# A change to a kernel

A Trainium2 kernel in Tile. Each change is traced through the code before it is run; then its result is given, and at the end why.

## The inputs

From the reference program:

~~~python
kernel_name = 'mk_adaln_ffn_d2_seqx_r4_bd91c2'
~~~

The reference program's inputs, by name, type and shape:

~~~text
x: float32 [128, 64, 1024]
cond_128: float32 [128, 128]
fside_S_0: float32 [64]
L0_cond_W0: float32 [128, 128]
L0_cond_b0: float32 [128]
L0_cond_W1: float32 [128, 128]
L0_cond_b1: float32 [128]
L0_cond_W2: float32 [128, 8]
L0_cond_b2: float32 [8]
L0_cond_weight: float32 [8, 64, 64, 1]
L0_cond_bias_k: float32 [8, 64]
L0_ffn_W_base: float32 [1024, 1024]
L0_ffn_b_base: float32 [1024]
L0_ffn_W_gate: float32 [8, 1024]
L0_ffn_W_thr: float32 [1, 1024]
L0_ffn_b_thr: float32 [1]
L0_ffn_A: float32 [8, 16, 1024]
L0_ffn_B: float32 [8, 1024, 16]
L1_cond_weight: float32 [64, 16, 9]
L1_cond_c_weight: float32 [64, 128]
L1_ffn_gate_w: float32 [8, 1024]
L1_ffn_base_w: float32 [1024, 1024]
L1_ffn_base_b: float32 [1024]
L1_ffn_lora_A: float32 [8, 16, 1024]
L1_ffn_lora_B: float32 [8, 1024, 16]
~~~

## The kernel

This version passes the check below.

~~~python
import itertools
from contextlib import ExitStack
import concourse.bass as bass
import concourse.tile as tile
from concourse import mybir
from concourse.masks import make_identity
from concourse._compat import with_exitstack
F32 = mybir.dt.float32
FR = mybir.dt.float32r
BF = mybir.dt.bfloat16
U32 = mybir.dt.uint32
AF = mybir.ActivationFunctionType
ALU = mybir.AluOpType
AX = mybir.AxisListType
PSUM = bass.MemoryType.PSUM
DRAM = bass.MemoryType.DRAM
P = 128
H = 1024
KC = H // P
KH = KC // 2
NBLK = 64
NSUP = NBLK // 2
E = 8
ER = 128
NG = ER + 10
CUT = {
    "a": (290, ((NG, 0, 152), (0, 152, 442)), 0),
    "b": (292, ((0, 442, 732), (0, 732, H)), 580),
}
NR = 292
NCOL = 2 * 290 + 2 * 292
PIECE = 73
@with_exitstack
def two_layers(
    ctx: ExitStack,
    tc: tile.TileContext,
    x: bass.AP,
    chain: bass.AP,
    rows: bass.AP,
    mixi: bass.AP,
    mixw: bass.AP,
    mixb: bass.AP,
    w0a: bass.AP,
    w0b: bass.AP,
    bias0: bass.AP,
    lb0: bass.AP,
    toep: bass.AP,
    w1a: bass.AP,
    w1b: bass.AP,
    bias1: bass.AP,
    lb1: bass.AP,
    out: bass.AP,
):
    nc = tc.nc
    const = ctx.enter_context(tc.tile_pool(name="const", bufs=1))
    dram = ctx.enter_context(tc.tile_pool(name="dram", bufs=1, space=DRAM))
    wa_pool = ctx.enter_context(tc.tile_pool(name="wa", bufs=1))
    wb_pool = ctx.enter_context(tc.tile_pool(name="wb", bufs=1))
    xin = ctx.enter_context(tc.tile_pool(name="xin", bufs=2))
    half = ctx.enter_context(tc.tile_pool(name="half", bufs=1))
    small = ctx.enter_context(tc.tile_pool(name="small", bufs=2))
    res = ctx.enter_context(tc.tile_pool(name="res", bufs=2))
    ps_m = ctx.enter_context(tc.tile_pool(name="ps_m", bufs=2, space=PSUM))
    ps_c = ctx.enter_context(tc.tile_pool(name="ps_c", bufs=6, space=PSUM))
    def psm(name):
        return ps_m.tile([P, 512], F32, name=name, tag="m")
    def psc(name):
        return ps_c.tile([P, 512], F32, name=name, tag="c")
    def room(pool, tag):
        return pool.tile([P, 2, KH * CUT[tag[1]][0]], F32, name=f"room_{tag}_{next(serial)}", tag=tag)
    serial = itertools.count()
    warm = res.tile([P, 512], BF, name="warm", tag="c11", bufs=2)
    nc.vector.memset(warm, 0.0)
    scratch = const.tile([P, 2 * NCOL], F32, name="scratch", tag="lora")
    taken = 0
    def take(n):
        nonlocal taken
        taken += n
        return scratch[:, taken - n : taken]
    hot = take(1)
    nc.scalar.activation(hot, warm[:, 0:1], AF.Gelu)
    chain_sb = take(3 * P + E + 64 + 2)
    nc.sync.dma_start(out=chain_sb, in_=chain)
    rows_sb = take(E + 64)
    nc.scalar.dma_start(out=rows_sb, in_=rows[0 : E + 64].partition_broadcast(P))
    bthr_sb = const.tile([P, 1], F32, name="bthr_sb")
    nc.scalar.dma_start(out=bthr_sb, in_=rows[E + 64 :].partition_broadcast(P))
    mixi_sb = take(E * 64)
    nc.sync.dma_start(out=mixi_sb, in_=mixi)
    mixw_sb = [
        room(wb_pool, tag).rearrange("p a c -> p (a c)")[:, 0:2048].rearrange("p (q c) -> p q c", q=4)
        for tag in ("wb1", "wb2")
    ]
    for t in mixw_sb:
        nc.gpsimd.memset(t, 0.0)
    mixb_sb = take(64)
    nc.vector.memset(mixb_sb, 0.0)
    nc.sync.dma_start(out=mixb_sb[0:E], in_=mixb)
    attT = take(P)
    nc.vector.memset(attT, 0.0)
    cond_sb, cW0_sb, cW1_sb, cW2_sb, cwT_sb, cb0_sb, cb1_sb = (
        chain_sb[:, c0:c1]
        for c0, c1 in (
            (0, P), (P, 2 * P), (2 * P, 3 * P), (3 * P, 3 * P + E), (3 * P + E, 3 * P + E + 64),
            (3 * P + E + 64, 3 * P + E + 65), (3 * P + E + 65, 3 * P + E + 66),
        )
    )
    cb2_sb, fs_sb = rows_sb[:, 0:E], rows_sb[:, E : E + 64]
    ident = const.tile([P, P], F32, name="ident")
    make_identity(nc, ident)
    iota = const.tile([P, E], F32, name="iota")
    nc.gpsimd.iota(iota, pattern=[[1, E]], base=0, channel_multiplier=0, allow_small_or_imprecise_dtypes=True)
    diag = const.tile([P, 8, P], F32, name="diag", tag="toep")
    nc.gpsimd.memset(diag[:, 0:4], 0.0)
    nbthr = const.tile([P, 1], F32, name="nbthr")
    nc.vector.tensor_scalar_mul(nbthr, bthr_sb, -1.0)
    def xtile(name, slot):
        return xin.tile([P, 8 * (P + 1)], F32, name=name, tag=f"x{slot}")
    def load_x(i):
        t = xtile(f"x_{i}", i // 2 % 2)
        nc.sync.dma_start(out=t[:, 0:H], in_=x[i])
        return t[:, 0:H]
    def split(hi, lo, raw, eng=nc.vector):
        nc.scalar.copy(hi, raw)
        eng.tensor_sub(lo, raw, hi.bitcast(F32))
    class Weights:
        SUMS = {5: (0, 1), 6: (3, 5), 7: (3, 0), 4: (2, 6)}
        def __init__(self, src, layer, g):
            self.src, self.layer, self.g = src, layer, g
            self.n = CUT[g][0]
            self.pool = wa_pool if g == "a" else wb_pool
            self.w = {}
            self.raw = {}
        def __getitem__(self, p):
            return self.w[p]
        def alloc(self, p, tag=None):
            t = self.pool.tile(
                [P, 2, KH, self.n], FR, name=f"w{self.layer}{self.g}{p}", tag=f"w{self.g}{tag or p}"
            )
            self.w[p] = t[:, 0], t[:, 1]
            return t
        def view(self, r):
            return r[:, 0 : KH * self.n].rearrange("p (k c) -> p k c", k=KH)
        def load(self, p, r, eng=nc.sync):
            eng.dma_start(out=r[:, 0 : KH * self.n], in_=self.src[:, (1, 0, 3, 2).index(p)])
            self.raw[p] = self.view(r)
        def sum(self, p, r=None):
            a, b = self.SUMS[p]
            r = self.raw[a if p in (4, 6) else b] if r is None else self.view(r)
            nc.gpsimd.tensor_sub(r, self.raw[a], self.raw[b])
            self.raw[p] = r
        def split(self, p, eng=nc.vector, tag=None):
            self.alloc(p, tag)
            for k in range(0, KH, 2):
                split(*(v[:, k : k + 2] for v in (*self.w[p], self.raw[p])), eng)
    class Lora:
        def __init__(self, src, name):
            self.src, self.name = src, name
        def load(self, r, eng=nc.sync):
            self.raw = r[:, 0:NCOL]
            eng.dma_start(out=self.raw, in_=self.src)
        def split(self):
            self.alloc()
            split(self.t[:, 0], self.t[:, 1], self.raw)
        def alloc(self):
            self.t = const.tile([P, 2, NCOL], FR, name=self.name, tag="lora")
        def part(self, i):
            c = slice(i * NCOL // 4, (i + 1) * NCOL // 4)
            r = res.tile([P, NR], F32, name=f"{self.name}{i}", tag="c11", bufs=2)[:, 0 : NCOL // 4]
            nc.sync.dma_start(out=r, in_=self.src[:, c])
            split(self.t[:, 0, c], self.t[:, 1, c], r)
    class Ahead:
        def __init__(self):
            self.room = diag[:, 4:8].rearrange("p k c -> p (k c)")
            self.w = {
                (g, p): dram.tile([P, 2, KH * CUT[g][0]], F32, name=f"wd{g}{p}") for g in "ab" for p in (4, 5, 6, 7)
            }
            self.queue = []
            self.pair = 3
            self.steps = self.all()
        def slot(self, i, k=1):
            v = self.room[:, i * PIECE : (i + k) * PIECE]
            return v if k == 1 else v.rearrange("p (k c) -> p k c", k=k)
        def later(self, out, in_):
            self.queue.append((out, in_))
        def split(self, s, dst, c0, m):
            i = self.pair
            self.pair = 8 - i
            hi, lo = self.slot(i)[:, 0:m], self.slot(i + 1)[:, 0:m]
            nc.vector.tensor_copy(hi.bitcast(FR), s)
            nc.vector.tensor_sub(lo.bitcast(FR), s, hi)
            self.later(dst[:, :, c0 : c0 + m], self.slot(i, 2)[:, :, 0:m])
        def all(self):
            units = [(W, c) for W in (W1a, W1b) for c in range(0, KH * W.n, PIECE)]
            def load(i, u, q):
                if u < len(units):
                    W, c = units[u]
                    m = min(PIECE, KH * W.n - c)
                    self.later(self.slot(i)[:, 0:m], W.src[:, q, c : c + m])
            for i in range(3):
                load(i, 0, i)
            yield
            yield
            for u, (W, c) in enumerate(units):
                m = min(PIECE, KH * W.n - c)
                s0, s1, s2 = (self.slot(i)[:, 0:m] for i in range(3))
                nc.gpsimd.tensor_sub(s0, s1, s0)
                yield
                self.split(s0, self.w[W.g, 5], c, m)
                nc.gpsimd.tensor_sub(s1, s2, s1)
                nc.gpsimd.tensor_sub(s0, s2, s0)
                load(2, u, 3)
                yield
                self.split(s1, self.w[W.g, 7], c, m)
                load(1, u + 1, 1)
                yield
                self.split(s0, self.w[W.g, 6], c, m)
                nc.gpsimd.tensor_sub(s2, s2, s0)
                load(0, u + 1, 0)
                yield
                self.split(s2, self.w[W.g, 4], c, m)
                load(2, u + 1, 2)
                yield
        def step(self):
            for out_, in_ in self.queue:
                nc.scalar.dma_start(out=out_, in_=in_)
            self.queue = []
            next(self.steps, None)
        def fetch(self, W, p):
            nc.gpsimd.dma_start(out=W.alloc(p), in_=self.w[W.g, p].rearrange("p h (k c) -> p h k c", k=KH))
    def bias_row(src, name, eng=nc.scalar):
        t = const.tile([P, H], F32, name=name, tag="bias")
        eng.dma_start(out=t, in_=src.partition_broadcast(P))
        return t
    order = tc.manual_schedule()
    order.__enter__()
    def spin(name, n):
        t = psc(name)
        for _ in range(n):
            nc.tensor.matmul(t, lhsT=warm[:, 0:P], rhs=warm, start=True, stop=True)
    W0a = Weights(w0a, 0, "a")
    W0b = Weights(w0b, 0, "b")
    W1a = Weights(w1a, 1, "a")
    W1b = Weights(w1b, 1, "b")
    B0 = Lora(lb0, "lora0")
    B1 = Lora(lb1, "lora1")
    aggb = dram.tile([NBLK, P], F32, name="aggb")
    ctxb = dram.tile([NBLK, P], F32, name="ctxb")
    r4, r6, r3, r5, r7 = (room(wb_pool, f"wb{p}") for p in (4, 6, 3, 5, 7))
    xs = {}
    W0a.load(1, r4[:, 0])
    xs[1] = load_x(1)
    for i, t in enumerate(mixw_sb):
        nc.sync.dma_start(
            out=t[0:E], in_=mixw[:, i * 2048 : (i + 1) * 2048].rearrange("p (q c) -> p q c", q=4)
        )
    W0a.load(0, r4[:, 1])
    W0a.load(3, r6[:, 0])
    xs[0] = load_x(0)
    W0a.load(2, r6[:, 1])
    W0b.load(1, r5[:, 0])
    W0b.load(0, r5[:, 1])
    bias0_sb = bias_row(bias0, "bias0_sb", nc.sync)
    W0b.load(3, r7[:, 0])
    W0b.load(2, r7[:, 1])
    spin("spin0", 8)
    hid = psm("hid0")
    nc.tensor.matmul(hid[:, 0:P], lhsT=cW0_sb, rhs=cond_sb, start=True, stop=True)
    h1 = take(P)
    nc.scalar.activation(h1, hid[:, 0:P], AF.Gelu, bias=cb0_sb)
    spin("spin1", 1)
    hid = psm("hid1")
    nc.tensor.matmul(hid[:, 0:P], lhsT=cW1_sb, rhs=h1, start=True, stop=True)
    h2 = take(P)
    nc.scalar.activation(h2, hid[:, 0:P], AF.Gelu, bias=cb1_sb)
    nc.scalar.activation(hot, h2[:, 0:1], AF.Exp)
    spin("spin2", 1)
    lg_ps = psm("lg_ps")
    nc.tensor.matmul(lg_ps[:, 0:E], lhsT=h2, rhs=cW2_sb, start=True, stop=True)
    spin("spin3", 6)
    sel = take(2 * P).rearrange("p (t b c) -> p t b c", t=2, b=2)
    nc.vector.tensor_copy(
        sel, ident[:, 0:4].rearrange("p (t b) -> p t b", t=2).unsqueeze(3).to_broadcast([P, 2, 2, 64])
    )
    lg = take(E)
    nc.vector.tensor_add(lg, lg_ps[:, 0:E], cb2_sb)
    nmx = take(1)
    nc.vector.tensor_reduce(nmx, lg, AX.X, ALU.max, negate=True)
    att, asum = take(E), take(1)
    nc.scalar.activation(att, lg, AF.Exp, bias=nmx, accum_out=asum)
    arec = take(1)
    nc.vector.reciprocal(arec, asum)
    nc.vector.tensor_scalar_mul(att, att, arec)
    bc_ps = psm("bc_ps")
    for t in range(2):
        nc.tensor.matmul(
            bc_ps[:, t * E : (t + 1) * E], lhsT=sel[:, t].rearrange("p b c -> p (b c)"), rhs=att,
            start=True, stop=True,
        )
    at_ps = psm("at_ps")
    nc.tensor.transpose(at_ps[0:E, 0:P], att, ident)
    bc = take(2 * E)
    nc.vector.tensor_copy(bc, bc_ps[:, 0 : 2 * E])
    nc.vector.tensor_copy(attT[0:E], at_ps[0:E, 0:P])
    def spare(t):
        return half.tile([P, KH * P], F32, name=f"room_{t}_{next(serial)}", tag=t)
    def first_mix(t, eng):
        m = mixi_sb.rearrange("p (e o) -> p e o", e=E)
        v = spare(("hA12", "lA12")[t]).rearrange("p (e o) -> p e o", e=E)
        eng.tensor_mul(v, m, bc[:, t * E : (t + 1) * E].unsqueeze(2).to_broadcast([P, E, 64]))
        eng.tensor_add(v[:, 0:4], v[:, 0:4], v[:, 4:8])
        eng.tensor_add(v[:, 0:2], v[:, 0:2], v[:, 2:4])
        for h in (slice(0, 64), slice(64, P)):
            eng.tensor_add(diag[h, t, h], v[h, 0], v[h, 1])
    ab_ps = psm("ab_ps")
    for b in range(4):
        nc.tensor.matmul(
            ab_ps[:, b * 64 : b * 64 + 64], lhsT=attT[:, b : b + 1].to_broadcast([P, P]), rhs=mixb_sb,
            start=True, stop=True,
        )
    nc.tensor.matmul(ab_ps[:, 256:320], lhsT=attT, rhs=mixb_sb, start=True, stop=True)
    nc.tensor.matmul(ab_ps[:, 320:384], lhsT=cond_sb, rhs=cwT_sb, start=True, stop=True)
    first_mix(1, nc.vector)
    first_mix(0, nc.gpsimd)
    ab0, ab, cx = take(2 * P), take(64), take(64)
    nc.vector.tensor_copy(ab0, ab_ps[:, 0:256])
    W0a.split(1)
    for p in (5, 6, 7):
        W0a.sum(p, r3[:, 0] if p == 6 else None)
    aggd = dram.tile([P, 64, 64], F32, name="aggd")
    def mixing(q):
        mp = psc(f"mp_{q}")
        nc.tensor.matmul(mp, lhsT=attT, rhs=mixw_sb[q // 4][:, q % 4], start=True, stop=True)
        if q < 4:
            agg = spare(("hS1", "lS1", "hS4", "lS4")[q])
        else:
            agg = r6[:, q // 6, q % 2 * 512 : (q % 2 + 1) * 512]
        nc.scalar.copy(agg, mp)
        nc.sync.dma_start(
            out=aggd.rearrange("b i o -> b (i o)")[:, q * 512 : (q + 1) * 512], in_=agg
        )
    x1 = [dram.tile([P, KC, P], F32, name=f"x1_{i}", tag=f"x1_{i}") for i in range(NBLK)]
    SLOT = {"A21": "ta", "A22": "tb", "A12": "tb", "S1": "tc", "A11": "td"}
    class Tokens:
        def __init__(self, name):
            self.name = name
            self.op = {}
            self.t = {}
        def new(self, p):
            self.t[p] = half.tile([P, KH, P], F32, name=f"{p}_{self.name}", tag=SLOT[p])
        def load_ab(self, t):
            i = 2 * self.j + t
            self.ab[t] = res.tile([P, P], F32, name=f"ab{t}_{self.name}", tag="ab", bufs=1)
            nc.sync.dma_start(out=self.ab[t], in_=self.rows[i].partition_broadcast(P))
        def parts(self, p):
            self.high(p)
            self.low(p)
        def high(self, p):
            h = half.tile([P, KH, P], FR, name=f"h{p}_{self.name}", tag="h" + p)
            nc.scalar.copy(h, self.t[p])
            self.op[p] = (h, half.tile([P, KH, P], FR, name=f"l{p}_{self.name}", tag="l" + p))
        def low(self, p):
            h, l = self.op[p]
            nc.vector.tensor_sub(l, self.t[p], h.bitcast(F32))
        def s1(self, eng=nc.gpsimd):
            self.new("S1")
            eng.tensor_add(self.t["S1"], self.t["A21"], self.t["A22"])
        def s2(self):
            self.t["S2"] = t = self.t["A11"]
            nc.vector.tensor_sub(t, self.t["S1"], t)
        def s3(self):
            self.t["S3"] = t = self.t["A21"]
            nc.vector.tensor_sub(t, self.t["A11"], t)
        def s4(self):
            self.t["S4"] = t = self.t["A12"]
            nc.vector.tensor_sub(t, t, self.t["S2"])
    LEFT = {1: "A11", 2: "A12", 3: "S4", 4: "A22", 5: "S1", 6: "S2", 7: "S3"}
    def prod(p, ps, tok, w, n, first):
        h, l = tok.op[LEFT[p]]
        wt = w[p]
        for k in range(KH):
            for m, (lhs, rhs) in enumerate(((h, 0), (h, 1), (l, 0))):
                nc.tensor.matmul(
                    ps[:, 0:n], lhsT=lhs[:, k], rhs=wt[rhs][:, k],
                    start=first and k == 0 and m == 0, stop=k == KH - 1 and m == 2,
                    skip_group_check=not first,
                )
    class Nothing:
        def __getattr__(self, name):
            return lambda *_: None
    class Pair:
        def __init__(self, src, layer, Wa, Wb, B, gating):
            self.name = src.name
            self.src = src
            self.W, self.B = {"a": Wa, "b": Wb}, B
            self.gating = gating
            self.bank = {}
            self.r = {}
            self.hw = {}
        def prod(self, g, p):
            b = {1: "X", 2: "X", 6: "Y", 7: "Y", 5: "Z", 3: "Z", 4: "V"}[p]
            first = p in (1, 6, 5, 4)
            if first:
                self.bank[g + b] = psc(f"{g}{b}_{self.name}")
            prod(p, self.bank[g + b], self.src, self.W[g], CUT[g][0], first)
        def rtile(self, g, what, bufs=1):
            t = res.tile([P, NR], F32, name=f"{what}_{g}{self.name}", tag=what, bufs=bufs)
            self.r[g + what] = t
            return t[:, 0 : CUT[g][0]]
        def keep(self, g):
            nc.scalar.copy(self.rtile(g, "p1", 2), self.bank[g + "X"][:, 0 : CUT[g][0]])
        def part(self, g, what):
            n = CUT[g][0]
            nc.vector.tensor_add(self.rtile(g, what), self.bank[g + "Y"][:, 0:n], self.r[g + "p1"][:, 0:n])
        def rest(self, g):
            self.add_resid(nc.gpsimd, self.r[g + "r1"], g, 0, 1)
        def both(self, g):
            n = CUT[g][0]
            p1 = self.r[g + "p1"]
            nc.vector.tensor_add(p1[:, 0:n], self.bank[g + "Z"][:, 0:n], p1[:, 0:n])
            self.add_resid(nc.gpsimd, self.r[g + "r2"], g, 1, 0)
            self.add_resid(nc.gpsimd, p1, g, 1, 1)
        def gate(self, t):
            nm = f"{self.name}_{t}"
            hw = small.tile([P, NG], F32, name=f"hw_{nm}", tag="hw", bufs=1)
            if t == 0:
                src = self.bank["aX"]
            else:
                src = hw
                nc.vector.tensor_add(src, self.bank["aV"][:, 0:NG], self.r["ar2"][:, 0:NG])
            w = self.gating(nm, src[:, ER:NG])
            nc.vector.tensor_mul(
                hw[:, 0:ER].rearrange("p (e r) -> p e r", e=E),
                src[:, 0:ER].rearrange("p (e r) -> p e r", e=E),
                w.unsqueeze(2).to_broadcast([P, E, 16]),
            )
            self.hw[t] = hw
        def turn(self, t):
            nm = f"{self.name}_{t}"
            tp = psm(f"tp_{nm}")
            nc.tensor.transpose(tp[:, 0:P], self.hw[t][:, 0:ER], ident)
            hh = small.tile([P, P], FR, name=f"hh_{nm}", tag="hh")
            hl = small.tile([P, P], FR, name=f"hl_{nm}", tag="hl")
            nc.scalar.copy(hh, tp[:, 0:P])
            nc.vector.tensor_sub(hl, tp[:, 0:P], hh.bitcast(F32))
            self.hw[t] = (hh, hl)
        def moe(self, g, b):
            t, d = {"X": (0, 0), "Z": (0, 1), "V": (1, 0), "Y": (1, 1)}[b]
            n, _, off = CUT[g]
            hh, hl = self.hw[t]
            c = slice(off + d * n, off + (d + 1) * n)
            bh, bl = self.B.t[:, 0, c], self.B.t[:, 1, c]
            for m, (lhs, rhs) in enumerate(((hh, bh), (hh, bl), (hl, bh))):
                nc.tensor.matmul(
                    self.bank[g + b][:, 0:n], lhsT=lhs, rhs=rhs, start=False, stop=m == 2,
                    skip_group_check=True,
                )
        def add_resid(self, eng, dst, g, t, d, other=None):
            o, c0, c1 = CUT[g][1][d]
            for v, a0, a1 in self.src.resid(t, c0, c1):
                dd = dst[:, o + a0 - c0 : o + a1 - c0]
                src = dd if other is None else other[:, o + a0 - c0 : o + a1 - c0]
                if len(v.shape) == 3:
                    dd = dd.rearrange("p (u v) -> p u v", u=v.shape[1])
                    src = src.rearrange("p (u v) -> p u v", u=v.shape[1])
                eng.tensor_add(dd, src, v)
        def done(self, g, b):
            t, d = {"X": (0, 0), "Z": (0, 1), "V": (1, 0), "Y": (1, 1)}[b]
            o, c0, c1 = CUT[g][1][d]
            m = o + c1 - c0
            if b == "X":
                self.rtile(g, "c11", 2)
                dst = self.r[g + "c11"]
                self.add_resid(nc.vector, dst, g, 0, 0, self.bank[g + "X"])
            else:
                dst = src = self.r[g + {"Z": "r1", "V": "r2", "Y": "p1"}[b]]
                if g + b == "bZ":
                    self.rtile(g, "c11", 2)
                    dst = self.r[g + "c11"]
                nc.vector.tensor_add(dst[:, o:m], self.bank[g + b][:, o:m], src[:, o:m])
            self.src.store(t, c0, c1, dst[:, o:m])
    def pieces(v, row, c0, c1):
        _, nrow, width = v.shape
        boxes = []
        c = c0
        while c < c1:
            u, a = row(c // width), c % width
            if a or c1 - c < width:
                m = min(width - a, c1 - c)
                boxes.append((v[:, u, a : a + m], c, c + m))
            else:
                k = 1
                while c + (k + 1) * width <= c1 and row(c // width + k) == u + k:
                    k += 1
                m = k * width
                boxes.append((v[:, u : u + k], c, c + m))
            c += m
        return boxes
    fill = []
    def gap(n=1):
        for _ in range(min(n, len(fill))):
            fill.pop(0)()
    def gate0(nm, g):
        mx = small.tile([P, 1], F32, name=f"nm_{nm}", tag="nm")
        nc.vector.tensor_reduce(mx, g[:, 0:E], AX.X, ALU.max, negate=True)
        ex = small.tile([P, E], F32, name=f"ex_{nm}", tag="ex")
        es = small.tile([P, 1], F32, name=f"es_{nm}", tag="es")
        nc.scalar.activation(ex, g[:, 0:E], AF.Exp, bias=mx, accum_out=es)
        th = small.tile([P, 1], F32, name=f"th_{nm}", tag="th")
        nc.scalar.activation(th, g[:, E : E + 1], AF.Exp, bias=nbthr, scale=-1.0)
        gap(2)
        nc.vector.tensor_scalar(th, th, 1.0, 8.0, ALU.add, ALU.mult)
        nc.vector.reciprocal(th, th)
        er = small.tile([P, 1], F32, name=f"er_{nm}", tag="er")
        nc.vector.reciprocal(er, es)
        gap()
        ad = small.tile([P, E], F32, name=f"ad_{nm}", tag="ad")
        nc.vector.tensor_scalar(ad, ex, er, th, ALU.mult, ALU.subtract)
        gap()
        nc.vector.tensor_scalar_max(ad, ad, 0.0)
        gap()
        ws = small.tile([P, 1], F32, name=f"ws_{nm}", tag="ws")
        nc.vector.tensor_reduce(ws, ad, AX.X, ALU.add)
        gap()
        wz = small.tile([P, 1], F32, name=f"wz_{nm}", tag="wz")
        nc.vector.scalar_tensor_tensor(wz, ws, 0.0, ws, ALU.is_equal, ALU.add)
        nc.vector.reciprocal(wz, wz)
        w = small.tile([P, E], F32, name=f"w_{nm}", tag="wt")
        gap(9)
        nc.vector.tensor_scalar(w, ad, wz, 2.0, ALU.mult, ALU.mult)
        return w
    class Source0(Tokens):
        def __init__(self, j):
            super().__init__(f"a{j}")
            self.rows = aggb
            self.j = j
            self.x = {}
            self.ab = {}
        def loads(self):
            self.load(1)
            if self.j > 1:
                self.load(0)
                self.mixing()
        def load(self, t):
            self.x[t] = load_x(2 * self.j + t)
        def mixing(self):
            for t in (1, 0):
                i = 2 * self.j + t
                dg = diag[:, 2 * (self.j % 2) + t, :]
                for b in range(2):
                    nc.sync.dma_start(out=dg[64 * b : 64 * b + 64, 64 * b : 64 * b + 64], in_=aggd[2 * i + b])
        def block(self, t, n):
            p = (("A11", "A12"), ("A21", "A22"))[t][n]
            self.new(p)
            m = psm(f"mx_{self.name}_{t}_{n}")
            xt = self.x[t]
            dg = diag[:, 2 * (self.j % 2) + t, :]
            for q in range(KH):
                k = KH * n + q
                nc.tensor.matmul(
                    m[:, q * P : (q + 1) * P], lhsT=xt[:, k * P : (k + 1) * P], rhs=dg, start=True, stop=True
                )
            nc.vector.tensor_add(
                self.t[p],
                m.rearrange("p (k c) -> p k c", k=KH),
                self.ab[t].unsqueeze(1).to_broadcast([P, KH, P]),
            )
        def plus(self, t):
            nc.gpsimd.tensor_add(self.x[t], self.x[t], bias0_sb)
        def resid(self, t, c0, c1):
            return pieces(self.x[t].rearrange("p (t s) -> p s t", s=8), lambda u: (u + 4) % 8, c0, c1)
        def store(self, t, c0, c1, src):
            o = x1[2 * self.j + t].rearrange("p s t -> p (s t)")
            nc.sync.dma_start(out=o[:, c0:c1], in_=src)
        def residual(self):
            pass
        def residual_plus(self):
            pass
    def gate1(nm, g):
        mx = small.tile([P, E], F32, name=f"mx_{nm}", tag="ex")
        nc.vector.max(mx, g[:, 0:E])
        ix = small.tile([P, E], U32, name=f"ix_{nm}", tag="ix")
        nc.vector.max_index(ix, mx, g[:, 0:E])
        df = small.tile([P, 1], F32, name=f"df_{nm}", tag="nm")
        nc.vector.tensor_sub(df, mx[:, 1:2], mx[:, 0:1])
        w2 = small.tile([P, 1], F32, name=f"w2_{nm}", tag="es")
        nc.scalar.activation(w2, df, AF.Exp)
        w1_ = small.tile([P, 1], F32, name=f"w1_{nm}", tag="th")
        nc.vector.tensor_scalar(w1_, w2, 1.0, 0.5, ALU.add, ALU.mult)
        nc.vector.reciprocal(w1_, w1_)
        nc.vector.tensor_mul(w2, w2, w1_)
        o1 = small.tile([P, E], F32, name=f"o1_{nm}", tag="ad")
        nc.vector.scalar_tensor_tensor(
            o1, iota, ix[:, 0:1], w1_.to_broadcast([P, E]), ALU.is_equal, ALU.mult
        )
        o2 = small.tile([P, E], F32, name=f"o2_{nm}", tag="ad2")
        nc.vector.scalar_tensor_tensor(
            o2, iota, ix[:, 1:2], w2.to_broadcast([P, E]), ALU.is_equal, ALU.mult
        )
        w = small.tile([P, E], F32, name=f"w_{nm}", tag="wt")
        nc.vector.tensor_add(w, o1, o2)
        return w
    class Source1(Tokens):
        def __init__(self, j):
            super().__init__(f"b{j}")
            self.rows = ctxb
            self.j = j
            self.x = {}
            self.ab = {}
            self.r = {}
        def loads(self):
            for t in (1, 0):
                i = 2 * self.j + t
                xf = xtile(f"xc_{i}", 0)
                xc = xf.rearrange("p (s t) -> p s t", s=8)
                nc.gpsimd.memset(xc[0:64, :, 0:1], 0.0)
                nc.gpsimd.memset(xc[64:128, :, P : P + 1], 0.0)
                v = x1[i].rearrange("(g c) s t -> s c g t", c=16)
                for s in range(8):
                    o = 1 if s < 4 else 0
                    nc.sync.dma_start(out=xc[16 * s : 16 * s + 16, :, o : o + P], in_=v[s])
                self.x[t] = xc
                if t and not self.j:
                    nc.sync.dma_start(out=toep_sb, in_=toep)
        def plus(self, t):
            pass
        def residual(self):
            for t in (0, 1):
                i = 2 * self.j + t
                r = xtile(f"xr_{i}", 1)
                rv = r[:, 0:H].rearrange("p (s t) -> p s t", s=8)
                nc.sync.dma_start(out=rv[:, 4:8], in_=x1[i][:, 0:4])
                nc.sync.dma_start(out=rv[:, 0:4], in_=x1[i][:, 4:8])
                self.r[t] = r[:, 0:H]
        def residual_plus(self):
            for t in (0, 1):
                nc.gpsimd.tensor_add(self.r[t], self.r[t], bias1_sb)
        def block(self, t, n):
            lo_, hi_ = (("A11", "A12"), ("A21", "A22"))[t]
            if n == 0:
                self.new(lo_)
                self.new(hi_)
            m = psm(f"cv_{self.name}_{t}_{n}")
            xc = self.x[t]
            for g in range(4):
                for j in range(2):
                    nc.tensor.matmul(
                        m[:, g * P : (g + 1) * P],
                        lhsT=xc[:, 4 * n + g, j : j + P],
                        rhs=toep_sb[:, g, j, :],
                        start=j == 0,
                        stop=j == 1,
                    )
            mv = m.rearrange("p (g q o) -> p g q o", g=4, q=8)
            bv = self.ab[t][:, 64 * n : 64 * n + 64].rearrange("p (g o) -> p g o", g=4).unsqueeze(2)
            for q0, p in ((0, lo_), (KH, hi_)):
                nc.vector.tensor_add(
                    self.t[p][:, :, 64 * n : 64 * n + 64].rearrange("p q (g o) -> p g q o", g=4),
                    mv[:, :, q0 : q0 + KH],
                    bv.to_broadcast([P, 4, KH, 16]),
                )
        def resid(self, t, c0, c1):
            return pieces(self.r[t].rearrange("p (s t) -> p t s", s=8), lambda u: u, c0, c1)
        def store(self, t, c0, c1, src):
            nc.sync.dma_start(out=out[2 * self.j + t][:, c0:c1], in_=src)
    def run_pair(pr, nxt, steps=None):
        steps = steps or {}
        def at(place):
            for f in steps.get(place, ()):
                f()
        def loads():
            nxt.load_ab(1)
            nxt.loads()
        pr.src.residual()
        at("a0")
        loads()
        pr.prod("a", 1)
        pr.keep("a")
        at("a1")
        pr.prod("a", 6)
        pr.part("a", "r1")
        at("a6")
        pr.prod("a", 2)
        pr.gate(0)
        pr.src.residual_plus()
        at("a2")
        pr.prod("a", 7)
        pr.part("a", "r2")
        pr.rest("a")
        at("a7")
        pr.prod("a", 5)
        pr.both("a")
        at("a5")
        pr.prod("a", 4)
        at("v4")
        pr.turn(0)
        at("t0")
        pr.gate(1)
        at("a4")
        pr.prod("a", 3)
        at("a3")
        for b in "XZ":
            pr.moe("a", b)
            pr.done("a", b)
        at("b0")
        pr.prod("b", 4)
        nxt.block(1, 0)
        nxt.block(1, 1)
        nxt.load_ab(0)
        pr.turn(1)
        at("b4")
        pr.prod("b", 1)
        pr.keep("b")
        nxt.s1()
        nxt.parts("A22")
        for b in "VY":
            pr.moe("a", b)
            pr.done("a", b)
        at("b1")
        pr.prod("b", 6)
        pr.part("b", "r1")
        pr.rest("b")
        nxt.block(0, 0)
        nxt.block(0, 1)
        nxt.plus(1)
        at("b6")
        pr.prod("b", 2)
        nxt.parts("A11")
        nxt.s3()
        nxt.s2()
        at("b2")
        pr.prod("b", 7)
        pr.part("b", "r2")
        nxt.parts("S2")
        at("b7")
        pr.prod("b", 5)
        pr.both("b")
        nxt.plus(0)
        nxt.parts("A12")
        for b in "XV":
            pr.moe("b", b)
            pr.done("b", b)
        nxt.s4()
        at("b5")
        pr.prod("b", 3)
        nxt.parts("S3")
        for b in "YZ":
            pr.moe("b", b)
            pr.done("b", b)
        nxt.parts("S1")
        nxt.parts("S4")
        at("b3")
    src, second = Source0(0), Source0(1)
    src.x = xs
    src.ab = {t: ab0[:, t * P : (t + 1) * P] for t in range(2)}
    src.block(1, 0)
    W0a.split(3)
    mixing(0)
    src.block(1, 1)
    mixing(1)
    src.s1(nc.vector)
    nc.vector.tensor_copy(ab, ab_ps[:, 256:320])
    nc.vector.tensor_add(cx, ab_ps[:, 320:384], fs_sb)
    nc.scalar.dma_start(out=aggb.rearrange("n (b o) -> (n b) o", b=2), in_=ab)
    nc.scalar.dma_start(out=ctxb.rearrange("n (b o) -> (n b) o", b=2), in_=cx)
    src.block(0, 0)
    src.high("A11")
    src.s3()
    src.low("A11")
    mixing(2)
    src.high("A22")
    src.s2()
    src.high("S2")
    src.low("A22")
    mixing(3)
    src.block(0, 1)
    src.plus(1)
    src.low("S2")
    W0a.split(6)
    src.high("A12")
    src.low("A12")
    W0a.split(2)
    W0a.sum(4)
    src.high("S3")
    src.low("S3")
    def step(*fs):
        return [lambda: [f() for f in fs]]
    fifth = []
    def flat(v):
        return v.rearrange("p k c -> p (k c)")
    def sum5():
        n = KH * W0b.n
        for c, r in (
            (0, flat(diag[:, 4:8])),
            (512, spare(SLOT["S1"])),
            (1024, res.tile([P, NR], F32, name="room_c11", tag="c11", bufs=2)[:, 0 : n - 1024]),
        ):
            fifth.append((slice(c, min(c + 512, n)), r))
        for c, r in fifth:
            nc.gpsimd.tensor_sub(r, flat(W0b.raw[0])[:, c], flat(W0b.raw[1])[:, c])
        W0b.raw[5] = W0b.raw[0]
    def sum6():
        W0b.raw[6] = W0b.view(r3[:, 0])
        for c, r in fifth:
            nc.gpsimd.tensor_sub(flat(W0b.raw[6])[:, c], flat(W0b.raw[3])[:, c], r)
    def split5():
        W0b.alloc(5, 7)
        hi, lo = (flat(v) for v in W0b[5])
        for c, r in fifth:
            split(hi[:, c], lo[:, c], r)
    def part(W, p, *how, **kw):
        return lambda: W.split(p, *how, **kw)
    def total(W, p, r=None):
        return lambda: W.sum(p, r)
    def lows(W, p):
        def go():
            W.alloc(p)
            h, l = W[p]
            r = W.raw[p]
            if not fill:
                nc.scalar.copy(h, r)
            else:
                first = fill[0]
                fill[0] = lambda: (nc.scalar.copy(h, r), first())
            for k in range(KH):
                fill.append(lambda k=k: nc.vector.tensor_sub(l[:, k], r[:, k], h[:, k].bitcast(F32)))
        return go
    def left(p):
        return lambda: src0.parts(p)
    src0 = src
    steps0 = {
        "a1": step(part(W0a, 7), left("S1"), sum5, sum6),
        "a6": step(part(W0a, 5), lows(W0a, 4), total(W0b, 4, r3[:, 1]), lows(W0b, 1)),
        "a2": step(lambda: src0.plus(0), lambda: B0.load(r5[:, 0]), lambda: second.load(0)),
        "a7": step(src0.s4, lambda: mixing(4), lambda: mixing(5), lambda: src0.high("S4")),
        "a5": step(lambda: src0.low("S4")),
        "v4": step(lambda: mixing(6), lambda: mixing(7), second.mixing),
        "t0": step(lows(W0b, 4)),
        "a4": step(B0.split, total(W0b, 7)),
        "a3": step(part(W0b, 6), part(W0b, 7, tag=3)),
        "b0": step(part(W0b, 2), part(W0b, 3, nc.gpsimd, 5)),
        "b4": step(split5),
    }
    ahead = Ahead()
    rooms = {}
    def load(W, p, tag, i=0):
        def go():
            if i == 0:
                rooms[tag] = room(W0a.pool if tag[1] == "a" else W0b.pool, tag)
            r = rooms[tag][:, i]
            (B1.load(r, nc.scalar) if W is B1 else W.load(p, r, nc.scalar))
        return go
    def fetch(W, p):
        return lambda: ahead.fetch(W, p)
    def load_bias():
        nonlocal bias1_sb
        bias1_sb = bias_row(bias1, "bias1_sb")
    bias1_sb = None
    steps_mid = {k: [ahead.step] for k in ('a6', 'a2', 'a5', 'b4', 'b1', 'b6')}
    steps_last = {
        "a1": step(load(W1a, 2, "wa1")),
        "a6": step(load(W1a, 3, "wa1", 1)),
        "a5": step(part(W1a, 2)),
        "a4": step(fetch(W1a, 6)),
        "a3": step(fetch(W1a, 7), part(W1a, 3), load_bias),
        "b4": step(load(W1a, 1, "wb4")),
        "b6": step(load(W1b, 1, "wb4", 1), part(W1a, 1), fetch(W1a, 5)),
        "b2": step(fetch(W1a, 4), load(W1b, 2, "wb6")),
        "b7": step(part(W1b, 1), load(W1b, 3, "wb6", 1)),
        "b5": step(load(B1, 0, "wb7")),
        "b3": step(part(W1b, 2)),
    }
    steps1 = {
        "a1": step(fetch(W1b, 4), part(W1b, 3)),
        "a6": step(B1.split),
        "a7": step(fetch(W1b, 6)),
        "a4": step(fetch(W1b, 5)),
        "a3": step(fetch(W1b, 7)),
    }
    for j in range(NSUP):
        last_ = j == NSUP - 1
        if last_:
            toep_sb = const.tile([P, 4, 2, P], F32, name="toep_sb", tag="toep")
        nxt = Source1(0) if last_ else Source0(j + 1) if j else second
        run_pair(
            Pair(src, 0, W0a, W0b, B0, gate0), nxt, steps_last if last_ else steps_mid if j else steps0
        )
        src = nxt
    for j in range(NSUP):
        nxt = Source1(j + 1) if j + 1 < NSUP else Nothing()
        run_pair(Pair(src, 1, W1a, W1b, B1, gate1), nxt, None if j else steps1)
        src = nxt
    order.__exit__(None, None, None)
def _layout(a):
    import numpy as np
    f = {k: np.asarray(v) for k, v in a.items()}
    perm = np.arange(H).reshape(P, 8)[:, [4, 5, 6, 7, 0, 1, 2, 3]].T.reshape(-1)
    major = np.arange(H).reshape(P, 8).T.reshape(-1)
    def weights(base, low, gates, order, rows):
        bt = base.T[:, order]
        head = np.zeros((H, NG), np.float32)
        head[:, 0:ER] = low.reshape(ER, H).T
        n = ER
        for g in gates:
            head[:, n : n + g.shape[0]] = g.T
            n += g.shape[0]
        res = []
        for g in "ab":
            n, halves, _ = CUT[g]
            q = np.zeros((2, 2, P, KH, n), np.float32)
            for d, (o, c0, c1) in enumerate(halves):
                w = np.zeros((H, n), np.float32)
                if o:
                    w[:, 0:o] = head
                w[:, o : o + c1 - c0] = bt[:, c0:c1]
                q[:, d] = rows(w)
            res.append(q.reshape(4, P, KH * n)[[0, 1, 3, 2]].transpose(1, 0, 2))
        return res
    def lora(b, order):
        bt = b.transpose(0, 2, 1).reshape(ER, H)[:, order]
        res = np.zeros((ER, NCOL), np.float32)
        for n, halves, off in CUT.values():
            for d, (o, c0, c1) in enumerate(halves):
                res[:, off + d * n + o : off + d * n + o + c1 - c0] = bt[:, c0:c1]
        return res
    w0 = weights(
        f["L0_ffn_W_base"], f["L0_ffn_A"], [f["L0_ffn_W_gate"], f["L0_ffn_W_thr"]], perm,
        lambda w: w.reshape(2, KH, P, -1).transpose(0, 2, 1, 3),
    )
    ident = np.arange(H)
    w1 = weights(
        f["L1_ffn_base_w"], f["L1_ffn_lora_A"], [f["L1_ffn_gate_w"]], ident,
        lambda w: w.reshape(P, 2, KH, -1).transpose(1, 0, 2, 3),
    )
    mw = f["L0_cond_weight"][..., 0]
    cw = f["L1_cond_weight"].reshape(4, 16, 16, 9)
    toep = np.zeros((8, 16, 4, 2, 8, 16), np.float32)
    for s in range(8):
        for j in range(2):
            for p in range(8):
                k = 8 * j + s - p
                if 0 <= k <= 8:
                    toep[s, :, :, j, p, :] = cw[:, :, :, k].transpose(2, 0, 1)
    d = {
        "x": f["x"].reshape(NBLK, P, H),
        "chain": np.concatenate(
            [
                f["cond_128"].T, f["L0_cond_W0"], f["L0_cond_W1"], f["L0_cond_W2"], f["L1_cond_c_weight"].T,
                f["L0_cond_b0"].reshape(P, 1), f["L0_cond_b1"].reshape(P, 1),
            ],
            axis=1,
        ),
        "rows": np.concatenate([f["L0_cond_b2"], f["fside_S_0"], f["L0_ffn_b_thr"]]),
        "mixi": np.concatenate([mw.transpose(2, 0, 1).reshape(64, E * 64)] * 2),
        "mixw": mw.transpose(0, 2, 1).reshape(E, 64 * 64),
        "mixb": f["L0_cond_bias_k"],
        "w0a": w0[0],
        "w0b": w0[1],
        "bias0": f["L0_ffn_b_base"],
        "lb0": lora(f["L0_ffn_B"], perm),
        "toep": toep.reshape(P, 4, 2, P),
        "w1a": w1[0],
        "w1b": w1[1],
        "bias1": f["L1_ffn_base_b"][major],
        "lb1": lora(f["L1_ffn_lora_B"], ident),
    }
    return {k: np.ascontiguousarray(v) for k, v in d.items()}
def kernel(**inputs):
    import concourse.bacc as bacc
    from concourse.bass_utils import run_bass_kernel_spmd as run
    nc = bacc.Bacc("TRN2", target_bir_lowering=False, num_devices=1)
    arrays, args = {}, []
    for name, a in _layout(inputs).items():
        arrays[f"in_{name}"] = a
        args.append(nc.dram_tensor(f"in_{name}", a.shape, mybir.dt.from_np(a.dtype), kind="ExternalInput").ap())
    args.append(nc.dram_tensor("out_0", (NBLK, P, H), F32, kind="ExternalOutput").ap())
    with tile.TileContext(nc) as tc:
        two_layers(tc, *args)
    r = run(nc, [arrays], core_ids=[0])
    return r.results[0]["out_0"].reshape(P, 64, H)
~~~

## The check

Each version is built for the chip and then run in the instruction-level simulator with its race detector on. The run must end, and the outputs must be finite and agree with the reference within bounds. A version can fail by a data race, a semaphore race, a deadlock, NaN or inf, wrong values, a read of memory that it has not written, or a refusal by the build. The simulator fills memory that was never written with NaN and refuses most reads of bytes that still belong to an earlier tile. Tile gives a tile its slot at its first write; tiles of one tag take their slots in the order in which the code first writes them, while other ready work may be reordered; a deadlock over slots is found when the kernel is built.

## Change 1, to the kernel above

~~~diff
--- before.py
+++ after.py
@@ -160,8 +160,13 @@
             self.raw = r[:, 0:NCOL]
             eng.dma_start(out=self.raw, in_=self.src)
         def split(self):
+            self.high()
+            self.low()
+        def high(self):
             self.alloc()
-            split(self.t[:, 0], self.t[:, 1], self.raw)
+            nc.scalar.copy(self.t[:, 0], self.raw)
+        def low(self):
+            nc.vector.tensor_sub(self.t[:, 1], self.raw, self.t[:, 0].bitcast(F32))
         def alloc(self):
             self.t = const.tile([P, 2, NCOL], FR, name=self.name, tag="lora")
         def part(self, i):
@@ -830,13 +835,14 @@
     src0 = src
     steps0 = {
         "a1": step(part(W0a, 7), left("S1"), sum5, sum6),
-        "a6": step(part(W0a, 5), lows(W0a, 4), total(W0b, 4, r3[:, 1]), lows(W0b, 1)),
-        "a2": step(lambda: src0.plus(0), lambda: B0.load(r5[:, 0]), lambda: second.load(0)),
-        "a7": step(src0.s4, lambda: mixing(4), lambda: mixing(5), lambda: src0.high("S4")),
-        "a5": step(lambda: src0.low("S4")),
-        "v4": step(lambda: mixing(6), lambda: mixing(7), second.mixing),
+        "a6": step(
+            part(W0a, 5), lambda: B0.load(r4[:, 0]), lows(W0a, 4), total(W0b, 4, r3[:, 1]), lows(W0b, 1)
+        ),
+        "a2": step(lambda: src0.plus(0), lambda: second.load(0)),
+        "a7": step(src0.s4, lambda: [mixing(q) for q in range(4, 8)], B0.high, lambda: src0.high("S4")),
+        "a5": step(B0.low, lambda: src0.low("S4")),
         "t0": step(lows(W0b, 4)),
-        "a4": step(B0.split, total(W0b, 7)),
+        "a4": step(second.mixing, total(W0b, 7)),
         "a3": step(part(W0b, 6), part(W0b, 7, tag=3)),
         "b0": step(part(W0b, 2), part(W0b, 3, nc.gpsimd, 5)),
         "b4": step(split5),
~~~

### Trace

1. Hunks in order.
 - Hunk 1, `Lora.split` becomes `high` (alloc plus `nc.scalar.copy`) and `low` (`nc.vector.tensor_sub`). It touches the `const` pool, tag `lora`.
 - Hunk 2, `a6`: `B0.load` moves here from `a2`, and its staging goes from `r5[:, 0]` (tag `wb5`) to `r4[:, 0]` (tag `wb4`).
 - `a2`: the load is gone. `a7`: mixing 4 to 7 together, then `B0.high`, then `src0.high("S4")`. It touches PSUM tag `c`, `r6` and tag `lora`. `a5`: `B0.low` is added.
 - The `v4` key is gone. `a4`: `second.mixing` replaces `B0.split`; it touches `aggd` and `diag[:, 2:4]`.

2. `Lora` bodies. The old call was `split(self.t[:, 0], self.t[:, 1], self.raw)`, that is a ScalarE copy and then a VectorE subtract against `hi.bitcast(F32)`. `high` and `low` issue the same two instructions on the same operands. `B1.split` in `steps1["a6"]` runs them back to back, so layer 1 is unaltered. `self.t` is set in `high`, and `low` follows it at `a5`, so the name exists.

3. Size of the new staging place. `r4` is `[P, 2, KH * 292]`, so each half is 1168 floats. `NCOL` = 580 + 584 = 1164, and `load` takes `r[:, 0:NCOL]`. It fits within half 0 and does not reach `r4[:, 1]`.

4. Does `r4[:, 0]` still hold something needed at `a6`? `W0a.load(1, r4[:, 0])` puts raw[1] there. `W0a.split(1)` reads it. `sum(5)` has (a, b) = (0, 1) and writes into raw[1], so raw[5] is `r4[:, 0]`. `sum(6)` reads raw[5] and writes `r3[:, 0]`. `sum(7)` writes raw[0], which is `r4[:, 1]`. After the prologue the only reader of `r4[:, 0]` is `part(W0a, 5)`, the first entry of `a6`, and it runs its four instructions at once rather than through `fill`. The load is the entry after it. `lows(W0a, 4)` reads raw[4], which `sum(4)` left in raw[2] = `r6[:, 1]`. The DMA therefore comes after every reader in code order, on a tracked tile, and Tile makes it wait for them.

5. When does `wb4` change hands? The next tile of that tag is `W0b.alloc(4)` inside `lows(W0b, 4)` at `t0`. `run_pair` goes a6, a2, a7, a5, v4, t0. The new readers of `r4` are `B0.high` at `a7` and `B0.low` at `a5`, both ahead of `t0`. The last old reader, `part(W0a, 7)`, is at `a1`. The release therefore depends on nothing later than the first write of the new tile: no stale read, and no circular wait.

6. `r5[:, 0]` loses a writer. It keeps W0b raw[1], read by `sum5` and by the fills of `lows(W0b, 1)`. The next `wb5` tile is `part(W0b, 3, nc.gpsimd, 5)` at `b0`, behind `total(W0b, 7)`, which writes `r5[:, 1]`, and behind the reader of that sum, `part(W0b, 7, tag=3)` at `a3`. Removing the load takes nothing that these use.

7. Tag `lora` has one buffer, and `scratch` owns it. The new tile is first written by `B0.high` at `a7`, earlier than before. Does anything still read `scratch` after that? `mixing` uses `lhsT=attT`, and `attT` is `take(P)` from `scratch`. In the `a7` list, `[mixing(q) for q in range(4, 8)]` precedes `B0.high`, and with `v4` removed no other mixing call remains. `ab0` is read in `src.block`, all four calls of which are before the pair; `ab` and `cx` feed DMAs in the prologue; `nbthr` and `bthr_sb` are separate `const` tiles; `second` gets its rows through `load_ab` in a `res` tile. So mixing(7) is the last reader, and it stands just before the first write.

8. Mixing 6 and 7 come earlier and overwrite `r6[:, 1]`. By hand: q = 4 gives `r6[:, 0, 0:512]`, q = 5 gives `r6[:, 0, 512:1024]`, q = 6 gives `r6[:, 1, 0:512]`, q = 7 gives `r6[:, 1, 512:1024]`. W0a raw[4] sits in `r6[:, 1]` and is read by deferred closures, which would be a true fault if they were issued after `a7`. At `a6` `fill` starts empty, so `lows(W0a, 4)` issues its copy immediately and queues 4 subtracts; `lows(W0b, 1)` folds its copy into `fill[0]` and queues 4 more, 8 in all. `pr.gate(0)` comes next, before `a2`; `gate0` pops 2, then 1, 1, 1, 1, then up to 9, which empties the list. All reads of raw[4] are issued before `a7`. The `gap` calls in `gate0` close this. `r6[:, 0]` (raw[3]) was last read by the prologue's sums.

9. PSUM tag `c` with 6 banks. At `a7` of pair 0, aX and aY are live; both are still needed at the moe steps (X) and at `b1` (Y). Four `mp` tiles make 6, exactly the number of buffers. Next come aZ (prod 5) and aV (prod 4); they take banks released by the `mp` tiles, whose only reader is `nc.scalar.copy(agg, mp)`, issued ahead of them. Would strict rotation send aZ onto aX? The allocator takes slots from a free pool; in the passing order strict rotation would have put mp_6 on the bank of aX, which is live at `v4`, so rotation is not the policy. The old peak was also six: X, Y, Z, V and two `mp`. At each moment at most 6 are live, and each release depends on earlier code.

10. Waiting cycles at `a7`. ScalarE runs four `mp` copies, then `B0.high`, which waits for the B0 DMA, for mixing(7) on TensorE and for the other readers of `scratch`. Those matmuls need only free banks. The DMA is on sync, behind `load_ab` and the x load, and waits for `W0a.split(5)`. It sits before the stores of mixing(4..7) on that queue, whose copies precede `B0.high`. Every wait points backwards in code order. No cycle.

11. `second.mixing` at `a4` reads `aggd[2 * i + b]` for i = 3, 2, all columns, so it needs all eight stores; q = 0..3 are in the prologue and 4..7 at `a7`. It writes the diagonal blocks of `diag[:, 2]` and `diag[:, 3]`, whose other bytes come from the memset of `diag[:, 0:4]`. The consumer, `nxt.block(1, 0)`, is after `b0`. `sum5` stages in `diag[:, 4:8]`, a different range. Moving it later loses no order.

12. The remaining places: `B0.t` is first used by `pr.moe` after `a3`, with `high` and `low` both issued by `a5`. `at("v4")` finds no key and uses `()`. `wb6` is retaken by `part(W0b, 6)` at `a3`, after the mixing stores out of `r6`. Operands are SBUF for the subtract, and the copy out of PSUM stays on ScalarE.

13. Weighing. No fault survived. The riskiest new access is mixing(6) and mixing(7) overwriting `r6[:, 1]` before `v4`, closed by the `gap` calls in `gate0`; next is `B0.high` taking the slot of `scratch`, closed by the list order in `a7`. What uncertainty is left lies in the full use of six PSUM banks. The forecast is that the version passes.

Verdict before the run: it passes the check (chance of passing: 93 in 100).

### Result

The version passed the check.

## Why change 1 passed

A near version deadlocked:

~~~text
DeadlockException: Deadlock detected!
Tile lora0_498 (needed by I-499, InstTensorCopy from kernel.py::167) is waiting for a slot of tag 'lora' of pool 'const' (bufs=1); all of that tag's slots are held by scratch_86.
Tile mp_6_581 (needed by I-582, InstMatmult from kernel.py::338) is waiting for a slot of tag 'c' of pool 'ps_c' (bufs=6); all of that tag's slots are held by aV_a0_532, aX_a0_376, aY_a0_408, aZ_a0_511, mp_4_500, mp_5_504.
If the tiles on a line above must be live at the same time, raise bufs= for their tag or give some of them another tag.
  line 983, in kernel: with tile.TileContext(nc) as tc:
~~~

From that version to this one:

~~~diff
--- before.py
+++ after.py
@@ -840,8 +840,8 @@
         ),
         "a2": step(lambda: src0.plus(0), lambda: second.load(0)),
-        "a7": step(src0.s4, B0.high, lambda: mixing(4), lambda: mixing(5), lambda: src0.high("S4")),
+        "a7": step(src0.s4, lambda: [mixing(q) for q in range(4, 8)], B0.high, lambda: src0.high("S4")),
         "a5": step(B0.low, lambda: src0.low("S4")),
         "t0": step(lows(W0b, 4)),
-        "a4": step(lambda: mixing(6), lambda: mixing(7), second.mixing, total(W0b, 7)),
+        "a4": step(second.mixing, total(W0b, 7)),
         "a3": step(part(W0b, 6), part(W0b, 7, tag=3)),
         "b0": step(part(W0b, 2), part(W0b, 3, nc.gpsimd, 5)),
~~~

The easiest place to break was `B0.high` taking the single `lora` buffer from `scratch`. `attT` lies in `scratch`, and every `mixing` call reads it as `lhsT`, so the slot is free only after mixing(7). This version's `a7` entry, `lambda: [mixing(q) for q in range(4, 8)], B0.high`, puts all four calls first. With aX and aY live, four `mp` banks make six, and each is released by a copy ahead of `B0.high`.

In the near version `B0.high` stood before mixing(4), with mixing(6) and mixing(7) at `a4`. Its message shows I-499 waiting for `scratch`, and mp_6 (I-582) waiting while aX, aY, aZ, aV, mp_4 and mp_5 hold all six banks. The copies that would free mp_4 and mp_5 likely stood behind I-499 on ScalarE (the message does not name them; the kernel's `tc.manual_schedule()` keeps each engine's instructions in code order). So `scratch` waited for mp_6, mp_6 for a bank, and the bank for I-499. The rule, from the code and the message: with `bufs=1`, every reader of the old tile must be able to finish before the new tile's first write.

On a chip. No chip run of this version is shown, and a pass in the simulator leaves that open.

The trace in hindsight. The forecast was right. Step 7 decided it, with steps 9 and 10 closing the banks and the waits.

Step 5 is false in "The last old reader, `part(W0a, 7)`, is at `a1`": `part(W0a, 5)` reads `r4[:, 0]` later, at `a6`. Its conclusion stands, since `a6` precedes `t0`.

Step 8 is false in "was last read by the prologue's sums": `W0a.split(3)` reads raw[3] after those sums, still in the prologue, before mixing(4).

The other counts hold: 1164 of 1168 floats, eight queued subtracts emptied by the `gap` calls in `gate0`, six banks. The pass settles the doubt about full use of the six banks for the build and simulator. No step rested on left-out lines.

To carry over. When a first write into a one-buffer tag is moved earlier, list every remaining reader of the tile that holds the slot, and check that none of them needs a PSUM bank whose release is queued behind that write on the same engine.
